# A change to a kernel

A Trainium2 kernel in raw Bass. Each change is traced through the code before it is run; then its result is given, and at the end why.

## The inputs

From the reference program:

~~~python
kernel_name = 'mk_sandwich_d2_jaxref_r4_47f5c3'
~~~

The reference program's inputs, by name, type and shape:

~~~text
L0_attn_x: float32 [8, 1024, 256]
L0_attn_W_qkv: float32 [256, 768]
L0_attn_b_qkv: float32 [768]
L0_attn_W_proj: float32 [256, 256]
L0_attn_b_proj: float32 [256]
L0_ffn_weight: float32 [256, 256]
L0_ffn_disha: float32 [64, 256]
L1_attn_ln1_g: float32 [256]
L1_attn_ln1_b: float32 [256]
L1_attn_Wq: float32 [256, 1024]
L1_attn_Wk: float32 [256, 1024]
L1_attn_Wv: float32 [256, 1024]
L1_attn_Wo: float32 [1024, 256]
L1_attn_ln2_g: float32 [256]
L1_attn_ln2_b: float32 [256]
L1_attn_Wf1: float32 [256, 1024]
L1_attn_Wf2: float32 [1024, 256]
L1_ffn_Wg: float32 [256, 8]
L1_ffn_W1: float32 [8, 256, 1024]
L1_ffn_b1: float32 [8, 1024]
L1_ffn_W2: float32 [8, 1024, 256]
L1_ffn_b2: float32 [8, 256]
~~~

## The kernel

This version passes the check below. Parts that the changes do not touch are left out, as marked.

~~~python
import math
from contextlib import ExitStack
import concourse.bass as bass
from concourse import mybir
F32 = mybir.dt.float32
BF16 = mybir.dt.bfloat16
F32R = mybir.dt.float32r
I32 = mybir.dt.int32
U32 = mybir.dt.uint32
ALU = mybir.AluOpType
ACT = mybir.ActivationFunctionType
AX = mybir.AxisListType
P = 128
B, T, D = 8, 1024, 256
N = B * T
CD = D // P
TT = T // P
SPLIT = 4097.0
HALF = 512
EPS = 1e-5
EPS_DEN = 1e-6
NEG = -1e30
LEAST = -3.4e38
H0, DH0 = 16, 16
# ... lines 25 to 29 left out
H1, DH1 = 16, 64
E1 = H1 * DH1
DF = 1024
MF = DF // P
G4 = 4
SUP = T // (G4 * P)
DV = DH1 + 1
E, HE = 8, 1024
# ... lines 38 to 41 left out
RW = D + 4
# ... lines 43 to 48 left out
    def __init__(self, sem, name, slots, units):
        assert units % slots == 0
        self.slots, self.per = slots, units // slots
        self.start = 1 + self.per
        self.full = [sem(f"{name}_full{s}") for s in range(slots)]
        self.evacuated = [sem(f"{name}_evacuated{s}") for s in range(slots)]
# ... lines 55 to 60 left out
    def wait_evacuated(self, eng, b, u):
        eng.wait_ge(self.evacuated[u % self.slots], b * self.per + self.start + u // self.slots + 1)
# ... lines 63 to 68 left out
    def __init__(self, sem, name, per):
        self.sem, self.per, self.at = sem(name), per, 0
# ... lines 71 to 85 left out
def build(nc, x, W_qkv, b_qkv, W_proj, b_proj, weight, disha, g1, be1, Wq, Wk, Wv, Wo, g2, be2,
# ... lines 87 to 93 left out
    with ExitStack() as whole:
        def sb(name, shape, dt=F32):
            return whole.enter_context(nc.sbuf_tensor(name, shape, dt))
        ident = sb("ident", [P, P])
        spot = sb("spot", [P, G4])
        minus_half = sb("minus_half", [P, TT])
# ... lines 100 to 104 left out
        with ExitStack() as ctx:
            psum = [ctx.enter_context(nc.psum_tensor(name, [P, banks, HALF], F32))
                    for name, banks in (("l_general", 3), ("l_scores", 2), ("l_num", 2), ("l_update", 1))]
        with ExitStack() as ctx:
            softmax = softmax_layer(nc, ctx, ident, minus_half, spot, x_rows, W_qkv, b_qkv, W_proj, b_proj,
# ... lines 110 to 124 left out
def constants(nc, ident, minus_half, spot):
    with ExitStack() as ctx:
        made = ctx.enter_context(nc.semaphore("c_made"))
        number = ctx.enter_context(nc.sbuf_tensor("c_number", [P, G4], I32))
        with nc.Block() as block:
            @block.gpsimd
            def _(pool):
# ... lines 132 to 134 left out
                nc.gpsimd.affine_select(out=ident[:, :], in_=ident[:, :], compare_op=ALU.not_equal,
                                        fill=1.0, base=0, pattern=[[-1, P]],
                                        channel_multiplier=1).then_inc(made, 1)
# ... lines 138 to 145 left out
class LayerNorm:
    def __init__(self, nc, sb, sem, name, n, calls, minus_half, on_act=False):
        self.nc, self.n, self.calls, self.minus_half = nc, n, calls, minus_half
        self.on_act = on_act
        self.stats = sb(f"{name}_stats", [P, n, 6])
        self.mean = sb(f"{name}_mean", [P, n])
        self.ve = sb(f"{name}_ve", [P, n])
        self.rstd = sb(f"{name}_rstd", [P, n])
        self.var_ready, self.rstd_ready = sem(f"{name}_var_ready"), sem(f"{name}_rstd_ready")
        if on_act:
            self.shift = sb(f"{name}_shift", [P, n])
# ... lines 157 to 209 left out
def softmax_layer(nc, ctx, ident, minus_half, spot, x_rows, W_qkv, b_qkv, W_proj, b_proj, weight,
                  disha, x2_dram, rows_dram, sums_dram):
    HG = H0 // 4
    PAIRS = H0 // 2
    HB = H0 // 8
# ... lines 215 to 217 left out
    KQ = DH0 * len(QPART)
    KX = KQ + 2
# ... lines 220 to 226 left out
    def sb(name, shape, dt=F32):
        return ctx.enter_context(nc.sbuf_tensor(name, shape, dt))
    def sem(name):
        return ctx.enter_context(nc.semaphore(name))
    psum_r = ctx.enter_context(nc.psum_tensor("a_scores", [P, 3, 2, HALF], F32))
# ... lines 232 to 249 stand in the diff
    v_aug = sb("v_aug", [P, TT, H0 * DV0 + 32 - DV0])
    x_res = sb("x_res", [P, TT, D])
    att = sb("att", [P, TT, D])
    yT = sb("yT", [P, CD, T])
# ... lines 254 to 264 stand in the diff
    nm_hi = sb("nm_hi", [32, P], F32R)
    nm_lo = sb("nm_lo", [32, P], F32R)
    load = sem("a_weights_loaded")
    made = sem("a_masks_made")
    turned = sem("a_weight_turned")
    filled = sem("a_constants_filled")
# ... lines 271 to 277 stand in the diff
        @block.sync
        def _(sp):
# ... lines 280 to 287 stand in the diff
            sp.dma_start(bias_v[:, :], b_qkv[2 * D:3 * D].partition_broadcast(P)).then_inc(load, 16)
            sp.dma_start(bias_p[:, :], b_proj.partition_broadcast(P)).then_inc(load, 16)
            sp.dma_start(w_proj[:, :, :], W_proj.rearrange("(c p) n -> p c n", p=P)
                         ).then_inc(load, 16)
            for n in range(2 * HB):
                for g in range(2):
                    for h2 in range(2):
                        at = n * P + g * 64
                        src = b_qkv[at:at + 64].rearrange("(r h d) -> h d r", h=2, d=DH0)[h2]
# ... lines 297 to 303 stand in the diff
            nc.vector.memset(empty[:, :, 0:D], 0.0).then_inc(filled, 1)
            nc.vector.memset(empty[:, :, D + 1:RW], 0.0).then_inc(filled, 1)
            assert SPARE == G4
            nc.vector.tensor_scalar(empty[:, :, NUMBER], spot[:, :], float(N), None,
                                    ALU.add).then_inc(filled, 1)
            nc.vector.memset(one[:, :], 1.0).then_inc(filled, 1)
            dve.wait_ge(filled, 1)
            heads = v_aug[:, :, 0:H0 * DV0].rearrange("p j (h d) -> p j h d", d=DV0)
            nc.vector.memset(heads[:, :, :, DH0:DV0], 1.0).then_inc(filled, 1)
            dve.wait_ge(x_loaded, 16)
            for j in range(TT):
                last = nc.vector.bn_stats(ln_h.stats[:, j, :], x_in[:, j, :])
            chain_h.mark(last)
# ... lines 317 to 337 stand in the diff
            pool.wait_ge(made, 1)
            nc.gpsimd.affine_select(out=mask[:, HALF - P:HALF], in_=mask[:, HALF - P:HALF],
                                    compare_op=ALU.is_ge, fill=NEG, base=0, pattern=[[-1, P]],
                                    channel_multiplier=1).then_inc(made, 1)
            pool.wait_ge(made, 2)
            for h2 in range(2):
                rows = slice(64 * h2 + 32, 64 * h2 + 64)
                nc.gpsimd.memset(k_st[rows, :, :].bitcast(F32), 1.0).then_inc(made, 1)
                pool.wait_ge(made, 3 + h2)
# ... lines 347 to 350 left out
        def _(act):
            ln_h.wait_power(act, 0, 0)
            for j in range(TT):
                last = ln_h.apply(j, x_in[:, j, :], x_in[:, j, :])
                if j % 2 == 1:
                    last.then_inc(head_norm, 1)
# ... lines 357 to 363 stand in the diff
                                               weight_sb[:, o, c * P:(c + 1) * P], ident[:, :])
            last.then_inc(turned, 1)
    UNIT_AT = {1: ("YT", 0), 2: ("YT", 1), 3: ("END", 0), 4: ("YT", 2), 5: ("YT", 3),
               6: ("P", 0), 7: ("P", 1), 8: ("N", 1), 9: ("P", 2), 10: ("P", 3),
               11: ("OUT", 0), 12: ("T1", 0), 13: ("T1", 1), 14: ("OUT", 1), 15: ("T1", 2),
               16: ("T1", 3), 17: ("QK", 0), 18: ("QK", 1), 19: ("QK", 2), 20: ("N", 2),
# ... lines 370 to 401 left out
    T_SEQ = ([("END", 0)] + [("YT", i) for i in range(4)] + [("P", i) for i in range(4)] +
# ... lines 403 to 408 left out
    GU_LAST = g_units(0, False, True)
    GU_AFTER = {what: len(GU_LAST) + i for i, what in enumerate(T_SEQ)}
# ... lines 411 to 413 left out
    G = Ring(sem, "a_general", 1, PER_G)
# ... lines 415 to 425 left out
    x2_stored, res_loaded = sem("a_x2_stored"), sem("a_residual_loaded")
# ... lines 427 to 432 stand in the diff
    def cuts(k):
        return k // NSEG * len(CUT) + CUT.index(k % NSEG) + 1
    FOURS = SLOTS // P // SPARE
    PER = FOURS // B
    ZEROED = 16 * (B + FOURS + 1)
# ... lines 438 to 445 left out
    def of_sync(sp, prepare):
# ... lines 447 to 490 left out
        def turn(b, U, with_head, with_tail, more, prepare=None):
# ... lines 492 to 513 left out
            sp.dma_start(x_res[:, :, :], of_batch(xv, b)).then_inc(res_loaded, 16)
# ... lines 515 to 520 left out
        for f in range(B * PER, FOURS):
            sp.dma_start(zv[f], fours).then_inc(zeroed, 16)
        sp.dma_start(sums_dram[N:N + SPARE * P, :].rearrange("(q p) d -> p q d", p=P),
                     empty[:, :, 0:D]).then_inc(zeroed, 16)
        for b in range(1, B - 2):
            turn(b, GU_TURN, True, True, True)
        turn(B - 2, GU_TURN, True, True, False)
# ... lines 528 to 541 stand in the diff
                last = nc.tensor.transpose(psum_g[:, j * P:(j + 1) * P], of(src, j, c),
                                           ident[:, :])
# ... lines 544 to 546 left out
        def two_tiles(i, lhs, rhs):
            for jj in range(2):
                j = 2 * i + jj
                for c in range(CD):
# ... lines 551 to 556 stand in the diff
            u = U[what]
            if name == "T1":
                pe.wait_ge(head_norm, b * 4 + 2 * (i // CD) + 2)
            elif name == "T2":
                pe.wait_ge(tail_norm, b * 4 + 2 * (i // CD) + 2)
            elif name in ("OUT", "END"):
                v = i if name == "OUT" else 2 * HG - 1
# ... lines 564 to 576 left out
            elif name == "N":
                par = i % 2
                last = nc.tensor.matmul(psum_g[0:32, 0:P],
                                        mx[:, par, :, :, :].rearrange("p h r j -> p (h r j)"),
# ... lines 581 to 593 stand in the diff
                last = two_tiles(i, yT, w_ffn)
            last.then_inc(G.full[0], 1)
        def maxima(b, r, U, mk, pair):
# ... lines 597 to 601 left out
            for h2 in range(2):
                rows = slice(64 * h2, 64 * h2 + KQ)
# ... lines 604 to 608 left out
        def scores(b, U, k, pair):
# ... lines 610 to 614 left out
            for h2 in range(2):
                rows = slice(64 * h2, 64 * h2 + KX)
# ... lines 617 to 675 left out
        def wait_last_unit():
            G.wait_evacuated(pe, B - 1, GU_AFTER["F", 3])
        return last_values, last_unit, wait_last_unit
    def of_scalar(act, prepare):
        def take(b, r, U, what):
            name, i = what
            half, c = i // CD, i % CD
            if name == "QK":
                m, qk, half = i // 4, i // 2 % 2, i % 2
# ... lines 685 to 688 left out
                last = nc.scalar.activation(parts[:, qk, 1, half * HALF:(half + 1) * HALF].bitcast(F32),
                                            psum_g[:, :], ACT.Identity,
                                            bias=bias_qk[:, qk * HB + m:qk * HB + m + 1],
                                            scale=SCALE if qk == 0 else 1.0)
# ... lines 693 to 699 stand in the diff
                    last = nc.scalar.copy(att[:, 2 * i:2 * i + 2, :],
                                          psum_g[:, :].rearrange("p (j d) -> p j d", j=2))
            last.then_inc(G.evacuated[0], 1)
        def exponentials(b, RU, k, pair):
# ... lines 704 to 708 left out
            nc.scalar.activation(probs[:, k % 3, 2 * pair:2 * pair + 2, 0:w],
                                 psum_r[:, R.slot(u), :, 0:w],
                                 ACT.Exp).then_inc(R.evacuated[R.slot(u)], 1)
# ... lines 712 to 716 left out
        def tail_apply(b, call, i):
            ln_t.wait_power(act, b, call)
# ... lines 719 to 744 left out
    def of_gpsimd(pool, prepare):
        ones = one[:, :].broadcast_to([P, HALF])
        heads = v_aug[:, :, 0:H0 * DV0].rearrange("p j (h d) -> p j h d", d=DV0)
        def split(b, r, U, i):
            m, qk, half = i // 4, i // 2 % 2, i % 2
            cols = slice(half * HALF, (half + 1) * HALF)
# ... lines 751 to 769 left out
        def cut(b, RU, k):
# ... lines 771 to 774 left out
            nc.gpsimd.affine_select(out=p, in_=p, compare_op=ALU.is_ge, fill=0.0, base=0,
                                    pattern=[[0, 4], [1, P]],
                                    channel_multiplier=-1).then_inc(probs_cut, 1)
# ... lines 778 to 806 left out
        def before():
            for i in range(4):
                split(0, 0, GU_BEFORE, i)
            G.wait_evacuated(pool, 0, GU_BEFORE["V", 3])
# ... lines 811 to 815 left out
        def last_power(call):
            ln_t.power(pool, B - 1, call)
        def last_adds(call):
            if call == 0:
                pool.wait_ge(res_loaded, B * 16)
            for i in range(4):
# ... lines 822 to 827 stand in the diff
            hg, (j, k0, k1) = mk // NSEG % HG, PIECES[mk % NSEG]
            u, w, par = U["M", mk, pair], k1 - k0, mk // NSEG % 2
# ... lines 830 to 841 left out
            last.then_inc(R.evacuated[R.slot(u)], 1)
# ... lines 843 to 847 left out
        def minus(b, hg, r, u, before=None):
# ... lines 849 to 854 left out
            nc.vector.scalar_tensor_tensor(out=nm_lo[:, :], in0=psum_g[0:32, 0:P], scalar=-1.0,
                                           in1=nm_hi[:, :].bitcast(F32), op0=ALU.mult,
                                           op1=ALU.subtract).then_inc(G.evacuated[0], 1)
# ... lines 858 to 860 left out
        def invert(b, r, u):
            G.wait_full(dve, r, u)
            o = psum_g[:, :].rearrange("p (j h d) -> p j h d", j=4, h=4)
            nc.vector.reciprocal(rden[:, :, :, :], o[:, :, :, DH0:DV0]).then_inc(rden_ready, 1)
        def divide(b, r, u, v):
# ... lines 866 to 869 left out
            nc.vector.tensor_tensor(out.rearrange("p j (h d) -> p j h d", h=4), o[:, :, :, 0:DH0],
                                    rden[:, :, :, :].broadcast_to([P, 4, 4, DH0]), ALU.mult
                                    ).then_inc(G.evacuated[0], 1)
        def with_bias(r, u, out, bias):
            G.wait_full(dve, r, u)
            nc.vector.tensor_tensor(
# ... lines 876 to 885 stand in the diff
                minus(b, i % HG, r, u, r * 2 + (i - 1) // 2 + 1)
            elif name == "P":
# ... lines 888 to 894 left out
        def tail_statistics(b, r, U, call, tiles):
            src = x_res if call == 1 else att
            if call == 0:
                G.wait_evacuated(dve, r, U["P", tiles[-1] // 2])
            elif call == 1:
                dve.wait_ge(x1_ready, b * 4 + tiles[-1] // 2 + 1)
            else:
                G.wait_evacuated(dve, r, U["F", tiles[-1] // 2])
# ... lines 903 to 907 left out
        def head_statistics(b, tiles):
            dve.wait_ge(x_loaded, b * 16 + 16)
            for j in tiles:
                last = nc.vector.bn_stats(ln_h.stats[:, j, :], x_in[:, j, :])
# ... lines 912 to 918 stand in the diff
                more = mk < NK or with_head
                what = UNIT_AT.get(k - 1)
                if what and what[0] in ON_DVE and kept(what, with_head, with_tail):
                    of = (b - 1 if what[0] in TAIL_UNITS else
                          b + 1 if what[0] in HEAD_UNITS or what == ("N", 4) else b)
# ... lines 924 to 950 left out
                if with_tail and k in TAIL_SUM:
                    ln_t.sum_second(dve, b - 1, chain_t)
                if prepare is not None:
                    prepare(k)
        def summed(ln, b, chain):
            ln.sum_first(dve, b, chain)
# ... lines 957 to 962 stand in the diff
                for pair in range(2):
# ... lines 964 to 969 left out
        last = B - 1
# ... lines 971 to 983 left out
        def wait_zeroed():
            dve.wait_ge(zeroed, ZEROED)
# ... lines 986 to 990 left out
def linear_layer(nc, softmax, psum, ident, minus_half, spot, x2_dram, g1, be1, Wq, Wk, Wv, Wo,
                 g2, be2, Wf1, Wf2, Wg, x3_dram, rows_dram, W1, W2, raw_e, e_loaded):
    NP = H1 // 2
    NG = H1 // 4
    ME = E1 // P
# ... lines 996 to 999 left out
    EW = 32
# ... lines 1001 to 1022 left out
    with ExitStack() as ctx:
        def sem(name):
            return ctx.enter_context(nc.semaphore(name))
        R = 3
        psum_g, psum_a, psum_n = psum[0], psum[1], psum[2]
# ... lines 1028 to 1043 stand in the diff
        w_raw = at(W_AT + PART, "l_w_qkv_raw", [P, 3, CD, E1])
        sb = after(SMALL_AT)
        wg = sb("l_wg", [P, CD, EW])
        affine = sb("l_affine", [P, CD, 4])
        keep = sb("l_keep", [P, P], BF16)
        ones = sb("l_ones", [P, P], BF16)
        den = sb("l_den", [P, 2, 2, 4])
        index = sb("l_index", [P, E])
        best = sb("l_best", [P, 2, G4])
        which = sb("l_which", [P, 2, G4])
        picked = sb("l_picked", [P, 2, G4, E], BF16)
        both = sb("l_both", [P, G4, E], BF16)
        base = sb("l_base", [P, E])
        one = sb("l_one", [P, 1])
# ... lines 1058 to 1077 stand in the diff
        kept = sb("l_kept", [P, 2, G4])
        gap = sb("l_gap", [P, G4])
# ... lines 1080 to 1098 stand in the diff
        flat_k = kt[:, :, :].rearrange("p j (a n) -> p (j a) n", n=HALF)
        turned2, hidden = flat_k[:, 2:4, :], flat_k[:, 4:8, :]
        TMP = 4
        nT2_parts = {"hi": nT2_hi, "lo": nT2_lo}
# ... lines 1103 to 1108 left out
        load = sem("l_weights_loaded")
        raw_loaded = [sem(f"l_raw_weights_loaded{n}") for n in range(3)]
        made = sem("l_mask_made")
        MADE = 5 + E
        filled = sem("l_constants_filled")
# ... lines 1114 to 1117 left out
        G = Ring(sem, "l_general", R, N_ALL)
# ... lines 1119 to 1165 left out
        with nc.Block() as block:
            @block.sync
            def _(sp):
# ... lines 1169 to 1171 left out
                def load_parts():
# ... lines 1173 to 1181 left out
                    sp.dma_start(wg[:, :, 0:E], Wg.rearrange("(c p) n -> p c n", p=P)).then_inc(load, 16)
# ... lines 1183 to 1191 left out
                def group(g, b, s, U, first, last):
# ... lines 1193 to 1202 left out
                    if last:
                        sp.dma_start(x2[:, :, :], of_group(x2v, g)).then_inc(x2_loaded[1], 16)
# ... lines 1205 to 1218 stand in the diff
                store(NGR - 1)
                sp.wait_ge(x3_stored, NGR * 16)
            @block.tensor
            def _(pe):
# ... lines 1223 to 1230 left out
                def by_feature(g, u, m):
                    cols = slice(m * P, (m + 1) * P)
                    G.wait_free(pe, g, u)
                    terms = [(c, a, "hi") for c in range(CD) for a in ("hi", "lo")]
# ... lines 1235 to 1244 left out
                def feed_out(g, u, i):
                    G.wait_free(pe, g, u)
                    for jj in range(2):
                        j = 2 * i + jj
                        terms = [(m, a, b) for m in range(MF)
# ... lines 1250 to 1257 left out
                def attention_out(g, u, i):
                    G.wait_free(pe, g, u)
                    for jj in range(2):
                        j = 2 * i + jj
                        terms = [(m, a, b) for m in range(ME)
# ... lines 1263 to 1268 left out
                def score(g, d):
                    j = d // 2
                    cols = slice(j * P, (j + 1) * P)
                    for h2 in range(2):
                        A.wait_free(pe, g, 2 * d + h2)
                    for i in range(4):
                        for h2 in range(2):
                            p, rows = d % 2 * 4 + i, slice(64 * h2, 64 * h2 + 64)
# ... lines 1277 to 1293 left out
                def split_product(out, lhs, rhs):
                    terms = [(c, a, b) for c in range(CD)
# ... lines 1296 to 1345 left out
                def product(g, U, i):
                    u, cols = U["QK"] + i, slice(i % NP * P, (i % NP + 1) * P)
# ... lines 1348 to 1354 left out
                def wait_products(g, U):
                    for u in range(U["QK"] + NQK - R, U["QK"] + NQK):
                        G.wait_evacuated(pe, g, u)
# ... lines 1358 to 1601 left out
            def _(pool):
# ... lines 1603 to 1605 left out
                        nc.gpsimd.tensor_tensor(nT1["lo"][:, c, :], whole[:, c, :],
                                                nT1["hi"][:, c, :].bitcast(F32),
                                                ALU.subtract).then_inc(lo_ready, 1)
# ... lines 1609 to 1640 left out
                def group(g, b, s, U, first, last_group):
# ... lines 1642 to 1659 left out
                    if not last_group:
                        low(g + 1)
# ... lines 1662 to 1679 stand in the diff
                    pool.wait_ge(w_hi, n)
                    nc.gpsimd.tensor_tensor(w["lo"][:, :, :], raw_w[:, :, :], w["hi"][:, :, :].bitcast(F32),
                                            ALU.subtract).then_inc(w_lo, 1)
                last_power, last_adds, wait_turned = softmax["gpsimd"](pool, first_powers)
                last_power(0)
                wait_turned()
                nc.gpsimd.memset(state[:, :, :], 0.0).then_inc(cleared, 1)
# ... lines 1687 to 1698 left out
            def _(dve):
# ... lines 1700 to 1730 left out
                        nc.vector.tensor_copy(nT1["hi"][:, c, :], whole[:, c, :]).then_inc(hi_ready, 1)
# ... lines 1732 to 1734 left out
                        nc.vector.tensor_tensor(nT1["lo"][:, c, :], whole[:, c, :],
                                                nT1["hi"][:, c, :].bitcast(F32),
                                                ALU.subtract).then_inc(lo_ready, 1)
# ... lines 1738 to 1853 left out
                        nc.vector.tensor_tensor(oT["lo"][at],
                                                psum_g[:, G.slot(u), :].rearrange("p (m q) -> p m q", m=4),
                                                oT["hi"][at].bitcast(F32),
                                                ALU.subtract).then_inc(G.evacuated[G.slot(u)], 1)
# ... lines 1858 to 1885 left out
                    nc.vector.tensor_copy(w["hi"][:, :, :], raw_w[:, :, :]).then_inc(w_hi, 1)
                STATS_AT = {1: (0,), 2: (1,), 3: (2, 3)}
                def begin_first(U):
# ... lines 1889 to 1893 left out
                    nc.vector.memset(v_aug[:, :, :, DH1:DV], 1.0).then_inc(filled, 1)
# ... lines 1895 to 1906 left out
                def group(g, b, s, U, first, last_group):
                    if first:
                        begin_first(U)
                    else:
# ... lines 1911 to 1917 stand in the diff
                            high_late(2, raw_f[0], wf1, 32)
                        if not last_group and n in FIRST_NORMS:
                            first_norms(g + 1, b + s, 1 - s, FIRST_NORMS.index(n))
# ... lines 1921 to 1931 left out
                        if n == NCH - 1:
                            den_chain.wait(dve, g)
                            nc.vector.tensor_tensor(
# ... lines 1935 to 1937 left out
                                den[:, n % 2, 1, :].rearrange("p (h a) -> p h a", a=1).broadcast_to(
                                    [P, 4, DH1]), ALU.mult).then_inc(NUM.evacuated[NUM.slot(n)], 1)
                        if not first:
                            route(g - 1, n, 1)
                        if n % 2 == 1:
# ... lines 1943 to 1946 left out
                            for h2 in range(2):
                                rows, cols = slice(64 * h2, 64 * h2 + 64), slice(h2 * DV, h2 * DV + DV)
# ... lines 1949 to 1972 left out
                        nc.vector.tensor_tensor(nT2_parts["lo"][:, c, :], turned2[:, c, :],
                                                nT2_hi[:, c, :].bitcast(F32),
                                                ALU.subtract).then_inc(split_lo, 1)
                    for m in range(MF + 1):
                        if m < MF:
                            G.wait_evacuated(dve, g, U["F1"] + m)
                            nc.vector.tensor_copy(hT["hi"][:, m, :], hidden[:, m % TMP, :]
                                                  ).then_inc(split_hi, 1)
                        if m > 0:
                            dve.wait_ge(split_hi, g * NSPLIT + CD + m)
                            nc.vector.tensor_tensor(hT["lo"][:, m - 1, :], hidden[:, (m - 1) % TMP, :],
                                                    hT["hi"][:, m - 1, :].bitcast(F32), ALU.subtract).then_inc(split_lo, 1)
                    add_a3(g, s, U["F2"])
                def high_weights(n):
                    dve.wait_ge(raw_loaded[n], 16)
                    nc.vector.tensor_copy(part_of(w_qkv["hi"], n), part_of(w_raw, n)).then_inc(w_hi, 1)
                def low_weights(n):
                    dve.wait_ge(w_hi, n + 1)
                    nc.vector.tensor_tensor(part_of(w_qkv["lo"], n), part_of(w_raw, n),
                                            part_of(w_qkv["hi"], n).bitcast(F32),
                                            ALU.subtract).then_inc(w_lo, 1)
                def apply_first(call):
# ... lines 1995 to 1997 left out
                    for j in range(G4):
                        last = nc.vector.tensor_scalar(dst[:, j, :], src[:, j, :], ln1.rstd[:, j:j + 1],
# ... lines 2000 to 2005 stand in the diff
                        first_norms(0, 0, 0, 3 + (39, 40, 42).index(k))
                    elif k in (37, 44):
                        apply_first((37, 44).index(k))
                    elif k in (32, 38, 43):
# ... lines 2010 to 2017 stand in the diff
                dve.wait_ge(made, MADE)
                groups(dve, group)
                for part in range(8):
                    last_norms(NGR - 1, 1, part)
# ... lines 2022 to 2032 left out
def experts(nc, ident, rows_dram, raw, raw_loaded, W1, b1, W2, b2, sums_dram, x3_dram, held,
            x3_held):
    MH = HE // P
# ... lines 2036 to 2040 left out
    PAIRS = (("hi", "hi"), ("hi", "lo"), ("lo", "hi"))
# ... lines 2042 to 2058 left out
    with ExitStack() as ctx:
        def sb(name, shape, dt=F32):
            return ctx.enter_context(nc.sbuf_tensor(name, shape, dt))
        def sem(name):
            return ctx.enter_context(nc.semaphore(name))
# ... lines 2064 to 2066 left out
        w = {part: sb(f"e_weights_{part}", [P, 2, NW, HALF], F32R) for part in ("hi", "lo")}
        b1_sb = sb("e_b1", [P, 2, MH])
        b2_sb = sb("e_b2", [P, 2, D])
        rows = sb("e_rows", [P, 2, 4, RW])
# ... lines 2071 to 2076 left out
        rT = {part: sb(f"e_rT_{part}", [P, 2, CD, HALF], F32R) for part in ("hi", "lo")}
        hT = {part: sb(f"e_hT_{part}", [P, 2, MH, HALF], F32R) for part in ("hi", "lo")}
# ... lines 2079 to 2088 left out
        made = sem("e_constants_made")
# ... lines 2090 to 2273 left out
                    nc.vector.tensor_copy(hT["hi"][:, q % 2, m, 0:n], whole[:, what[3], 0:n]
                                          ).then_inc(h_hi, 1)
# ... lines 2276 to 2279 left out
                        nc.vector.tensor_tensor(w["lo"][:, q, m, :], raw[:, m, :],
                                                w["hi"][:, q, m, :].bitcast(F32),
                                                ALU.subtract).then_inc(lo_ready, 1)
# ... lines 2283 to 2287 left out
                        nc.vector.tensor_tensor(rT["lo"][:, q % 2, m, 0:n], psum_t[:, m, 0:n],
                                                rT["hi"][:, q % 2, m, 0:n].bitcast(F32),
                                                ALU.subtract).then_inc(TU.evacuated[m], 1)
                        return
                    dve.wait_ge(h_hi, i * (NQ * MH) + q * MH + m + 1)
                    nc.vector.tensor_tensor(hT["lo"][:, q % 2, m, 0:n], whole[:, what[3], 0:n],
                                            hT["hi"][:, q % 2, m, 0:n].bitcast(F32),
                                            ALU.subtract).then_inc(lo_ready, 1)
# ... lines 2296 to 2356 left out
def combine(nc, minus_half, sums_dram, x3_dram, held, x3_loaded, out_rows):
    NG = N // P // G4
    LNS, LOADS = 3, 4
    with ExitStack() as ctx:
        def sb(name, shape, dt=F32):
            return ctx.enter_context(nc.sbuf_tensor(name, shape, dt))
        def sem(name):
            return ctx.enter_context(nc.semaphore(name))
# ... lines 2365 to 2449 left out
~~~

## The check

Each version is built for the chip and then run in the instruction-level simulator with its race detector on. The run must end, and the outputs must be finite and agree with the reference within bounds. A version can fail by a data race, a semaphore race, a deadlock, NaN or inf, wrong values, a read of memory that it has not written, or a refusal by the build. The simulator fills memory that was never written with NaN and refuses most reads of bytes that still belong to an earlier tile.

## Change 1, to the kernel above

~~~diff
--- before.py
+++ after.py
@@ -232,18 +232,14 @@
     psum_o = ctx.enter_context(nc.psum_tensor("a_out", [P, HALF], F32))
     psum_g = ctx.enter_context(nc.psum_tensor("a_general", [P, HALF], F32))
     x_in = sb("x_in", [P, TT, D])
-    xnT = sb("xnT", [P, CD, T])
+    xnT = {part: sb(f"xnT_{part}", [P, CD, T], F32R) for part in ("hi", "lo")}
     parts = sb("parts", [P, 2, 2, T], F32R)
     v_new = sb("v_new", [P, TT, D])
-    w_qkv = sb("w_qkv", [P, CD, 3 * D])
+    w_qkv = {part: sb(f"w_qkv_{part}", [P, CD, 3 * D], F32R) for part in ("hi", "lo")}
+    PRODUCTS = (("hi", "hi"), ("lo", "hi"), ("hi", "lo"))
     bias_v = sb("bias_v", [P, D])
     bias_qk = sb("bias_qk", [P, 2 * HB])
     ln_h = LayerNorm(nc, sb, sem, "a_ln_head", TT, 1, minus_half, on_act=True)
-    sb("a_place_front", [P, 168])
-    ln_t = LayerNorm(nc, sb, sem, "a_ln_tail", TT, 3, minus_half, on_act=True)
-    rden = sb("rden", [P, 4, 4, 1])
-    one = sb("one", [P, 1])
-    sb("a_place_small", [P, 408])
     q_st = sb("q_st", [P, PAIRS, T], F32R)
     k_st = sb("k_st", [P, PAIRS, T], F32R)
     probs = sb("probs", [P, 3, 4, HALF])
@@ -254,11 +250,12 @@
     w_proj = sb("w_proj", [P, CD, D])
     w_ffn = sb("w_ffn", [P, CD, D])
     bias_p = sb("bias_p", [P, D])
+    ln_t = LayerNorm(nc, sb, sem, "a_ln_tail", TT, 3, minus_half, on_act=True)
+    rden = sb("rden", [P, 4, 4, 1])
+    one = sb("one", [P, 1])
     mask = sb("mask", [P, HALF])
-    sb("a_place_weights", [P, D])
     y = sb("y_att", [P, TT, D])
     oT = sb("oT", [P, 2, HALF])
-    sb("a_place_state", [P, 16])
     empty = sb("empty_row", [P, SPARE, RW])
     mx = sb("mx", [P, 2, 2, 2, TT])
     mxb = sb("mxb", [P, 2, 2, 2, TT // 2])
@@ -271,7 +268,7 @@
     x_loaded = sem("a_x_loaded")
     head_norm = sem("a_head_norm_applied")
     chain_h = Chain(sem, "a_head_chain", 3)
-    w_raw = x_res[:, :, :].rearrange("p j d -> p (j d)")[:, 0:CD * 2 * D].rearrange(
+    w_raw = x_res[:, :, :].rearrange("p j d -> p (j d)")[:, 0:CD * 3 * D].rearrange(
         "p (c n) -> p c n", c=CD)
     weight_sb, disha_sb = att[:, 0:CD, :], att[:, CD, :]
     with nc.Block() as block:
@@ -280,8 +277,7 @@
             sp.dma_start(x_in[:, :, :], x_rows[0:T, :].rearrange("(j p) d -> p j d", p=P)
                          ).then_inc(x_loaded, 16)
             w_view = W_qkv.rearrange("(c p) n -> p c n", p=P)
-            sp.dma_start(w_raw, w_view[:, :, 0:2 * D]).then_inc(load, 16)
-            sp.dma_start(w_qkv[:, :, 2 * D:3 * D], w_view[:, :, 2 * D:3 * D]).then_inc(load, 16)
+            sp.dma_start(w_raw, w_view).then_inc(load, 16)
             sp.dma_start(weight_sb, weight.rearrange("(c p) n -> p c n", p=P)).then_inc(load, 16)
             for a in range(2):
                 sp.dma_start(att[64 * a:64 * a + 64, CD, :], disha).then_inc(load, 16)
@@ -297,7 +293,7 @@
                         lo = 64 * g + 32 * h2
                         sp.dma_start(bias_qk[lo:lo + 32, n:n + 1], src,
                                      allow_slow_non_contiguous=True).then_inc(load, 16)
-            sp.wait_ge(load, 16 * (8 + 8 * HB))
+            sp.wait_ge(load, 16 * (7 + 8 * HB))
         @block.vector
         def _(dve):
             nc.vector.memset(v_aug[:, :, :], 0.0).then_inc(filled, 1)
@@ -317,21 +313,33 @@
             ln_h.sum_first(dve, 0, chain_h)
             ln_h.sum_second(dve, 0, chain_h)
             ln_h.sum_third(dve, 0, chain_h)
-            dve.wait_ge(load, 16 * (8 + 8 * HB))
+            dve.wait_ge(load, 16 * (7 + 8 * HB))
             nc.vector.tensor_scalar(bias_qk[:, 0:HB], bias_qk[:, 0:HB], SCALE, None,
                                     ALU.mult).then_inc(filled, 1)
+            def placed(part, c, cols):
+                return w_qkv[part][:, c, cols].rearrange("p (h d r) -> p r h d", h=2, d=DH0)
+            def given(c, cols):
+                return w_raw[:, c, cols].rearrange("p (r h d) -> p r h d", h=2, d=DH0)
             for c in range(CD):
                 for g in range(2 * 2 * HB):
                     cols = slice(g * 64, (g + 1) * 64)
-                    nc.vector.tensor_copy(
-                        w_qkv[:, c, cols].rearrange("p (h d r) -> p r h d", h=2, d=DH0),
-                        w_raw[:, c, cols].rearrange("p (r h d) -> p r h d", h=2, d=DH0)
-                        ).then_inc(filled, 1)
+                    nc.vector.tensor_copy(placed("hi", c, cols), given(c, cols)).then_inc(filled, 1)
+                nc.vector.tensor_copy(w_qkv["hi"][:, c, 2 * D:3 * D], w_raw[:, c, 2 * D:3 * D]
+                                      ).then_inc(filled, 1)
+            dve.wait_ge(filled, 7 + (4 * HB + 1) * CD)
+            for c in range(CD):
+                for g in range(2 * 2 * HB):
+                    cols = slice(g * 64, (g + 1) * 64)
+                    nc.vector.tensor_tensor(placed("lo", c, cols), given(c, cols),
+                                            placed("hi", c, cols).bitcast(F32), ALU.subtract).then_inc(filled, 1)
+                nc.vector.tensor_tensor(w_qkv["lo"][:, c, 2 * D:3 * D], w_raw[:, c, 2 * D:3 * D],
+                                        w_qkv["hi"][:, c, 2 * D:3 * D].bitcast(F32), ALU.subtract
+                                        ).then_inc(filled, 1)
             dve.wait_ge(turned, 1)
             for c in range(CD):
                 nc.vector.tensor_tensor(w_ffn[:, c, :], psum_r[:, 0, c, 0:D], disha_sb,
                                         ALU.add).then_inc(filled, 1)
-            dve.wait_ge(filled, 7 + 4 * HB * CD + CD)
+            dve.wait_ge(filled, 7 + 2 * (4 * HB + 1) * CD + CD)
         @block.gpsimd
         def _(pool):
             nc.gpsimd.memset(mask[:, :], 0.0).then_inc(made, 1)
@@ -357,7 +365,7 @@
             act.wait_ge(head_norm, TT // 2)
         @block.tensor
         def _(pe):
-            pe.wait_ge(load, 16 * (8 + 8 * HB))
+            pe.wait_ge(load, 16 * (7 + 8 * HB))
             for c in range(CD):
                 for o in range(CD):
                     last = nc.tensor.transpose(psum_r[:, 0, c, o * P:(o + 1) * P],
@@ -427,6 +435,7 @@
     v_copied = sem("a_v_copied")
     rden_ready = sem("a_denominators_ready")
     zeroed = sem("a_rows_zeroed")
+    turned_hi = sem("a_turned_high")
     probs_cut = sem("a_probs_cut")
     cut_begun = masking = sem("a_masking_begun")
     CUT = [n for n in range(NSEG) if SEGS[n][2] == SEGS[n][0] * P]
@@ -528,14 +537,12 @@
         turn(B - 1, GU_LAST, False, True, False, prepare)
         def wait_scores():
             sp.wait_ge(pv_done, B * NK + PV0)
-        def wait_products():
-            G.wait_evacuated(sp, B - 1, GU_AFTER["F", 3])
         def store_last():
             store_x2(B - 1)
         def wait_stored():
             sp.wait_ge(x2_stored, B * 16)
             sp.wait_ge(zeroed, ZEROED)
-        return wait_scores, wait_products, store_last, wait_stored
+        return wait_scores, store_last, wait_stored
     def of_tensor(pe, prepare):
         def four_turned(src, of, c):
             for j in range(4):
@@ -551,6 +558,15 @@
                     last = nc.tensor.matmul(psum_g[:, jj * D:(jj + 1) * D],
                                             lhs[:, c, j * P:(j + 1) * P], rhs[:, c, :],
                                             start=(c == 0), stop=(c == CD - 1))
+            return last
+        def two_tiles_split(i, lhs, rhs):
+            for jj in range(2):
+                j = 2 * i + jj
+                terms = [(c, a, w) for c in range(CD) for a, w in PRODUCTS]
+                for t, (c, a, w) in enumerate(terms):
+                    last = nc.tensor.matmul(psum_g[:, jj * D:(jj + 1) * D],
+                                            lhs[a][:, c, j * P:(j + 1) * P], rhs[w][:, c, :],
+                                            start=(t == 0), stop=(t == len(terms) - 1))
             return last
         def unit(b, r, U, what):
             name, i = what
@@ -581,13 +597,14 @@
                                         ident[:, :], start=True, stop=True)
             elif name == "QK":
                 m, qk, half = i // 4, i // 2 % 2, i % 2
-                for c in range(CD):
+                terms = [(c, a, x) for c in range(CD) for a, x in PRODUCTS]
+                for t, (c, a, x) in enumerate(terms):
                     last = nc.tensor.matmul(psum_g[:, :],
-                                            w_qkv[:, c, qk * D + m * P:qk * D + (m + 1) * P],
-                                            xnT[:, c, half * HALF:(half + 1) * HALF],
-                                            start=(c == 0), stop=(c == CD - 1))
+                                            w_qkv[a][:, c, qk * D + m * P:qk * D + (m + 1) * P],
+                                            xnT[x][:, c, half * HALF:(half + 1) * HALF],
+                                            start=(t == 0), stop=(t == len(terms) - 1))
             elif name == "V":
-                last = two_tiles(i, xnT, w_qkv[:, :, 2 * D:3 * D])
+                last = two_tiles_split(i, xnT, {part: w_qkv[part][:, :, 2 * D:3 * D] for part in w_qkv})
             elif name == "P":
                 last = two_tiles(i, yT, w_proj)
             elif name == "F":
@@ -693,7 +710,9 @@
             else:
                 G.wait_full(act, r, U[what])
                 if name == "T1":
-                    last = nc.scalar.copy(xnT[:, c, half * HALF:(half + 1) * HALF], psum_g[:, :])
+                    nc.scalar.copy(xnT["hi"][:, c, half * HALF:(half + 1) * HALF], psum_g[:, :]
+                                   ).then_inc(turned_hi, 1)
+                    return
                 elif name in ("YT", "T2"):
                     last = nc.scalar.copy(yT[:, c, half * HALF:(half + 1) * HALF], psum_g[:, :])
                 elif name == "F":
@@ -822,6 +841,7 @@
                 add(B - 1, i, call)
         def wait_turned():
             G.wait_evacuated(pool, B - 1, GU_AFTER["END", 0])
+            pool.wait_ge(zeroed, ZEROED)
         return last_power, last_adds, wait_turned
     def of_vector(dve, prepare):
         def reduce(b, r, U, mk, pair):
@@ -876,10 +896,17 @@
                 out, psum_g[:, :].rearrange("p (j n) -> p j n", j=2),
                 bias[:, :].rearrange("p (a n) -> p a n", a=1).broadcast_to([P, 2, D]),
                 ALU.add).then_inc(G.evacuated[0], 1)
+        def low_turned(b, i):
+            dve.wait_ge(turned_hi, b * 4 + i + 1)
+            at = (slice(None), i % CD, slice(i // CD * HALF, (i // CD + 1) * HALF))
+            nc.vector.tensor_tensor(xnT["lo"][at], psum_g[:, :], xnT["hi"][at].bitcast(F32),
+                                    ALU.subtract).then_inc(G.evacuated[0], 1)
         def take(b, r, U, what):
             name, i = what
             u = U[what]
-            if name in ("OUT", "END"):
+            if name == "T1":
+                low_turned(b, i)
+            elif name in ("OUT", "END"):
                 invert(b, r, u)
                 divide(b, r, u, i if name == "OUT" else 2 * HG - 1)
             elif name == "N":
@@ -912,7 +939,7 @@
             if tiles[-1] == TT - 1:
                 chain_h.at = 0
                 chain_h.mark(last)
-        ON_DVE = ("OUT", "END", "N", "P", "V")
+        ON_DVE = ("OUT", "END", "N", "P", "V", "T1")
         def turn(b, U, RU, with_head, with_tail, prepare=None):
             for k in range(NK):
                 n, mk = k % NSEG, k + LM
@@ -957,6 +984,8 @@
             ln.sum_second(dve, b, chain)
             ln.sum_third(dve, b, chain)
         def before():
+            for i in range(4):
+                low_turned(0, i)
             for i in range(4):
                 with_bias(0, GU_BEFORE["V", i], v_new[:, 2 * i:2 * i + 2, :], bias_v)
             for mk in range(LM):
@@ -1028,16 +1057,15 @@
         psum_u = psum[3][:, 0, :]
         def at(offset, name, shape, dt=F32):
             return nc.alloc_sbuf_tensor_at(name, shape, dt, offset=offset)
-        def after(offset):
-            free = [offset]
-            def sb(name, shape, dt=F32):
-                here = free[0]
+        class after:
+            def __init__(self, offset):
+                self.start = self.free = offset
+            def __call__(self, name, shape, dt=F32):
+                self.start = self.free
                 size = math.prod(shape[1:]) * (2 if dt == BF16 else 4)
-                free[0] = here + -(-size // 32) * 32
-                return at(here, name, shape, dt)
-            return sb
-        W_AT, SMALL_AT, HEADS_AT, PROBS_AT, TAIL_AT, Y_AT, EMPTY_AT = (17088, 66656, 68288, 133824, 167584,
-                                                                       200352, 212704)
+                self.free = self.start + -(-size // 32) * 32
+                return at(self.start, name, shape, dt)
+        W_AT, SMALL_AT, TAIL_AT, END_AT = 17088, 66240, 179200, 211968
         PART = 4 * 3 * CD * E1
         w_qkv = {"hi": at(W_AT, "l_w_qkv_hi", [P, 3, CD, E1], F32R),
                  "lo": at(W_AT + PART, "l_w_qkv_lo", [P, 3, CD, E1], F32R)}
@@ -1058,20 +1086,37 @@
         row = sb("l_row", [P, 2, G4])
         token = sb("l_token", [P, G4])
         ln1 = LayerNorm(nc, sb, sem, "l_ln1", G4, 2, minus_half, on_act=True)
-        sb = after(HEADS_AT)
         x2 = sb("l_x2", [P, G4, D])
         norm = sb("l_norm", [P, G4, D])
         a3 = sb("l_a3", [P, 2, G4, D])
-        wo = {"hi": sb("l_wo_hi", [P, ME, D], F32R), "lo": sb("l_wo_lo", [P, ME, D], F32R)}
-        qT = sb("l_qT", [P, NP, HALF])
-        kT = sb("l_kT", [P, NP, HALF])
-        raw_o = at(HEADS_AT + 24576, "l_wo_raw", [P, ME, D])
-        hT = {"hi": at(HEADS_AT + 32768, "l_hT_hi", [P, MF, HALF], F32R),
-              "lo": at(HEADS_AT + 49152, "l_hT_lo", [P, MF, HALF], F32R)}
-        sb = after(PROBS_AT)
+        def split_place(name, shape, other_name, other_shape):
+            part = sb(name, shape, F32R)
+            return part, at(sb.start, other_name, other_shape)
+        wo = {"hi": sb("l_wo_hi", [P, ME, D], F32R)}
+        wo["lo"], raw_o = split_place("l_wo_lo", [P, ME, D], "l_wo_raw", [P, ME, D])
+        hT = {}
+        hT["hi"], qT = split_place("l_hT_hi", [P, MF, HALF], "l_qT", [P, NP, HALF])
+        hT["lo"], kT = split_place("l_hT_lo", [P, MF, HALF], "l_kT", [P, NP, HALF])
+        o = sb("l_o", [P, 2, E1])
+        rows = sb("l_rows", [P, G4, RW])
+        nT1_lo = at(sb.start, "l_nT1_lo", [P, CD, HALF], F32R)
         v_aug = sb("l_v", [P, G4, H1, DV])
         kt = sb("l_k", [P, G4, E1])
-        nT2_lo = at(PROBS_AT + 4 * G4 * H1 * DV, "l_nT2_lo", [P, CD, HALF], F32R)
+        nT2_lo = at(sb.start, "l_nT2_lo", [P, CD, HALF], F32R)
+        assert sb.free <= TAIL_AT
+        sb = after(TAIL_AT)
+        wf1 = {"hi": sb("l_wf1_hi", [P, CD, DF], F32R)}
+        wf1["lo"], raw_f1 = split_place("l_wf1_lo", [P, CD, DF], "l_wf1_raw", [P, CD, DF])
+        wf2 = {"hi": sb("l_wf2_hi", [P, MF, D], F32R)}
+        wf2["lo"], raw_f2 = split_place("l_wf2_lo", [P, MF, D], "l_wf2_raw", [P, MF, D])
+        raw_f = (raw_f1, raw_f2)
+        assert sb.free <= END_AT
+        sb = after(END_AT)
+        scores = sb("l_scores_kept", [P, 2, 2, 4, P])
+        nT2 = at(END_AT + 4096, "l_nT2", [P, CD, HALF])
+        nT2_hi = at(END_AT + 4096, "l_nT2_hi", [P, CD, HALF], F32R)
+        state = sb("l_state", [P, NP, 2 * DV])
+        nT1 = {"hi": sb("l_nT1_hi", [P, CD, HALF], F32R), "lo": nT1_lo}
         lg = sb("l_logits", [P, G4, E])
         t0 = sb("l_route", [P, 2, G4, E])
         to = sb("l_to", [P, 2, G4], I32)
@@ -1080,19 +1125,6 @@
         ex_gap = sb("l_exp_gap", [P, G4])
         total = sb("l_gate_total", [P, G4])
         ln2 = LayerNorm(nc, sb, sem, "l_ln2", G4, 1, minus_half)
-        sb = after(TAIL_AT)
-        wf1 = {"hi": sb("l_wf1_hi", [P, CD, DF], F32R), "lo": sb("l_wf1_lo", [P, CD, DF], F32R)}
-        wf2 = {"hi": sb("l_wf2_hi", [P, MF, D], F32R), "lo": sb("l_wf2_lo", [P, MF, D], F32R)}
-        raw_f = (at(TAIL_AT + 8192, "l_wf1_raw", [P, CD, DF]), at(TAIL_AT + 24576, "l_wf2_raw", [P, MF, D]))
-        sb = after(Y_AT)
-        scores = sb("l_scores_kept", [P, 2, 2, 4, P])
-        state = sb("l_state", [P, NP, 2 * DV])
-        nT2 = at(Y_AT + 4096, "l_nT2", [P, CD, HALF])
-        nT2_hi = at(Y_AT + 4096, "l_nT2_hi", [P, CD, HALF], F32R)
-        sb = after(EMPTY_AT)
-        nT1 = {"hi": sb("l_nT1_hi", [P, CD, HALF], F32R), "lo": at(EMPTY_AT + 4096, "l_nT1_lo", [P, CD, HALF], F32R)}
-        rows = sb("l_rows", [P, G4, RW])
-        o = sb("l_o", [P, 2, E1])
         ln3 = LayerNorm(nc, sb, sem, "l_ln3", G4, 2, minus_half)
         assert MF == ME
         oT = {"hi": hT["lo"], "lo": hT["hi"]}
@@ -1205,14 +1237,13 @@
                     else:
                         sp.dma_start(x2[:, :, :], of_group(x2v, g + 1)).then_inc(x2_loaded[0], 16)
                         load_again(g, g + 2)
-                wait_scores, wait_products, store_last, wait_stored = softmax["sync"](sp, load_parts)
+                wait_scores, store_last, wait_stored = softmax["sync"](sp, load_parts)
                 wait_scores()
                 load_late(0, raw_o, Wo)
                 sp.wait_ge(a3_ready, 1)
                 sp.dma_start(x2[:, :, :], of_group(x2v, 1)).then_inc(x2_loaded[0], 16)
-                wait_products()
+                store_last()
                 load_late(1, raw_f[1], Wf2)
-                store_last()
                 load_late(2, raw_f[0], Wf1)
                 wait_stored()
                 groups(sp, group)
@@ -1662,18 +1693,21 @@
                     ln2.power(pool, g, 0)
                     if s == 1 and not last_group:
                         nc.gpsimd.memset(state[:, :, :], 0.0).then_inc(cleared, 1)
-                nc.gpsimd.memset(keep[:, :], 1.0).then_inc(made, 1)
-                pool.wait_ge(made, 1)
-                nc.gpsimd.affine_select(out=keep[:, :], in_=keep[:, :], compare_op=ALU.is_ge,
-                                        fill=0.0, base=0, pattern=[[1, P]],
-                                        channel_multiplier=-1).then_inc(made, 1)
-                nc.gpsimd.memset(ones[:, :], 1.0).then_inc(made, 1)
-                nc.gpsimd.memset(one[:, :], 1.0).then_inc(made, 1)
-                nc.gpsimd.memset(base[:, :], -1.0).then_inc(made, 1)
-                for e in range(E):
-                    nc.gpsimd.memset(index[:, e:e + 1], float(e - E)).then_inc(made, 1)
-                pool.wait_ge(made, MADE)
+                def make_constants():
+                    nc.gpsimd.memset(keep[:, :], 1.0).then_inc(made, 1)
+                    pool.wait_ge(made, 1)
+                    nc.gpsimd.affine_select(out=keep[:, :], in_=keep[:, :], compare_op=ALU.is_ge,
+                                            fill=0.0, base=0, pattern=[[1, P]],
+                                            channel_multiplier=-1).then_inc(made, 1)
+                    nc.gpsimd.memset(ones[:, :], 1.0).then_inc(made, 1)
+                    nc.gpsimd.memset(one[:, :], 1.0).then_inc(made, 1)
+                    nc.gpsimd.memset(base[:, :], -1.0).then_inc(made, 1)
+                    for e in range(E):
+                        nc.gpsimd.memset(index[:, e:e + 1], float(e - E)).then_inc(made, 1)
+                    pool.wait_ge(made, MADE)
                 def first_powers(k):
+                    if k == 30:
+                        make_constants()
                     if k in (36, 43):
                         ln1.power(pool, 0, (36, 43).index(k))
                 def low_weights(n, raw_w, w):
@@ -1911,7 +1945,7 @@
                         begin(g, s, U)
                     for n in range(NCH):
                         j, g4 = n // NG, n % NG
-                        if first and n == 4:
+                        if first and n == 6:
                             high_late(1, raw_f[1], wf2, 32)
                         if first and n == 8:
                             wait_stored()
@@ -2000,6 +2034,9 @@
                                                        ln1.shift[:, j:j + 1], ALU.mult, ALU.add)
                     last.then_inc(ready, 1)
                 def first_group(k):
+                    if k == 14:
+                        nc.vector.tensor_copy(token[:, :], spot[:, :]).then_inc(filled, 1)
+                        nc.vector.memset(wg[:, :, :], 0.0).then_inc(filled, 1)
                     if k in (33, 34, 35):
                         first_norms(0, 0, 0, k - 33)
                     elif k in (39, 40, 42):
@@ -2010,8 +2047,6 @@
                         high_weights((32, 38, 43).index(k))
                     elif k in (36, 41, 45):
                         low_weights((36, 41, 45).index(k))
-                nc.vector.tensor_copy(token[:, :], spot[:, :]).then_inc(filled, 1)
-                nc.vector.memset(wg[:, :, :], 0.0).then_inc(filled, 1)
                 (last_attended, last_divide, last_bias, last_statistics, wait_zeroed,
                  wait_stored) = softmax["vector"](dve, first_group)
                 dve.wait_ge(filled, 2)
~~~

### Trace

1. Hunks, in order.
   - Softmax buffers: `xnT` and `w_qkv` become hi/lo F32R pairs, `ln_t`, `rden` and `one` move, and the `a_place_*` pads go.
   - `w_raw` grows to 3·D; the weight load becomes one DMA and the count 8 becomes 7.
   - DVE set-up: hi copies, a wait, lo subtractions and new `filled` totals.
   - New semaphore `turned_hi`. Sync loses `wait_products`.
   - PE: `two_tiles_split` and three-product QK and V.
   - ACT T1 writes hi only; DVE `low_turned` writes lo and evacuates; "T1" joins `ON_DVE`.
   - `wait_turned` also waits `zeroed`.
   - Linear layer: new offsets 66240, 179200, 211968 and new aliases.
   - SP stores before it loads Wf2; pool constants move to k=30; `high_late(1)` moves from n=4 to n=6; the `token`/`wg` fills move to k=14.

2. Softmax space, in bytes. The old offsets fix the start: 68288 minus the 51200 before `q_st` is 17088. New layout:
   - `x_in` 17088, xnT hi 25280, xnT lo 33472, `parts` 41664, `v_new` 58048.
   - w_qkv hi 66240, lo 72384, `bias_v` 78528, `bias_qk` 79552, ln_h 79584.
   - `q_st` 79904, `k_st` 112672, `probs` 145440, `v_aug` 170016.
   - `x_res` 179200, `att` 187392, `yT` 195584, `w_proj` 203776, `w_ffn` 205824, `bias_p` 207872.
   - ln_t 208896, rden 209216, one 209280, mask 209312, `y` 211360, `oT` 219552, `empty` 223648.
   - mx 227808, mxb 228064, nm_hi 228192, nm_lo 228704 to 229216.
   The Trainium skill's SBUF page gives 224 KiB per partition, 229376. The 16 KiB scratch fits below 17088, so at most 160 bytes remain. It fits.

3. Linear space. The smalls from 66240 take 1504 bytes.
   - x2 67744, norm 71840, a3 75936, wo hi 84128, wo lo/raw 92320, hT hi/qT 100512, hT lo/kT 116896.
   - o 133280, rows/nT1_lo 141472, v_aug 145632, kt/nT2_lo 162272 to 178656. The first assert (179200) holds.
   - wf1 and wf2 fill 179200 to 211968, so the second assert is met exactly.
   - scores 211968, state 220160, nT1 hi 224320, lg 228416, t0 228544, five 32-byte items, ln2 228960, ln3 229152 to 229344.
   The old ln3 also ended at 229344 (212704+4096+4160+8192+192). No overflow appears.

4. Load count. What remains is w_raw, weight, two disha, bias_v, bias_p and w_proj, which is 7. The bias_qk loops give 4·2·2 = 16 = 8·HB. `16 * (7 + 8 * HB)` matches. `w_raw` takes 1536 of x_res's 2048 floats.

5. `filled` in set-up. There are six early increments and bias_qk, so 7. Hi gives (8+1)·2 = 18, so `7 + (4 * HB + 1) * CD` = 25 holds before the first lo subtraction. Lo adds 18 and w_ffn 2; the final wait is 7+36+2. The `placed` view is (h d r) read as r h d: h and d merge and r steps one element. `divide` already gives tensor_tensor three free dims. Shapes agree.

6. T1 hand-over at batch 0. ACT waits for full, writes xnT hi and increments `turned_hi` to 1. DVE waits `b * 4 + i + 1` = 1, reads psum_g and hi, writes lo and increments `G.evacuated[0]`. Could ACT and DVE be in the bank together? The DVE read follows ACT's completion increment, so there is no collision. For i=3 the value is 4; for batch 7 it is 32. `of = ... b + 1 if what[0] in HEAD_UNITS` fits that count. PE's next unit needs the evacuation, which follows both writes, so QK reads finished hi and lo. The old double evacuation is avoided by ACT's `return`.

7. Overwriting xnT for the next batch: ACT's copy waits for T1's full, and PE's matmuls complete in order, so earlier QK/V reads are over. DVE follows ACT. Closed.

8. Could DVE and ACT block each other in `before()`? DVE takes four T1 lows, then V; ACT takes T1 and QK. This follows PE's order. In the turns DVE takes unit k-1 at step k. The ACT loop (lines 712-744) is left out; nothing printed shows ACT needing a later DVE step.

9. The product groups: QK runs t=0 to 5 with start at 0 and stop at 5. V closes the jj=0 group before jj=1 starts in the same bank, so clearing written bits does no harm, as the Trainium skill's PSUM page describes. Both operands are F32R. The dropped lo·lo term is small. The `V` dictionary slices match `rhs[w][:, c, :]`.

10. Linear smalls over the old w_qkv. `wg` at 66240 is zeroed at k=14 of the last turn. Is the softmax w_qkv still read? The last turn has no head, and DVE consumed batch 7's V units in the turn before. Pool's constants come at k=30, after its own split and V work. The DMAs into `affine` and `wg` sit in `load_parts`, whose waits are left out.

11. a3 slot 0 spans 75936 to 80032, touching the first 128 bytes of `q_st` pair 0. The first normalisation, which writes a3 slot 0, is applied at k=37. DVE took OUT 0 around k=12, and that unit follows the first head group's scores on PE. Ordered.

12. raw_o 92320 to 100512 lies on `q_st`, loaded after `wait_scores` with `B * NK + PV0`. nT1_lo now lies on `k_st` pair 7 and 128 bytes of `probs`. Its first write follows PE's transposes in l_general, whose banks are the old a_scores banks. The precise order against the last values is in omitted lines; qT, kT and v already needed that area free.

13. raw_f[1], 203776 to 211968, covers w_proj, w_ffn, bias_p, ln_t, rden, one, mask and 608 bytes of y. `wait_products` covered only the F products, not ln_t. The load now follows `store_last()`, which stores batch 7's x2; its final add depends on F, statistics, power and apply. So the missing wait is subsumed, and ln_t is covered too.

14. Does that new order deadlock? Store needs DVE's statistics, then the sums, ACT's apply and pool's adds. DVE waits for raw Wf2 at n=6, formerly n=4. If the third sum came at or after n=6, or pool took low wf2 before its adds, there would be a cycle. DVE 1921-1931 and pool 1642-1659 are left out. The move to n=6 and `wait_stored()` at n=8 fit sums finishing before n=6. The risk stays open without evidence of a cycle.

15. `state` 220160 to 224320 covers 672 bytes of `empty`, which zeroing DMAs read. The memset follows `wait_turned`, which now has `pool.wait_ge(zeroed, ZEROED)`. The full multiple of 16 means the DMAs are done. nT1 hi covers `empty` too; DVE has `wait_zeroed`. scores covers y and the start of oT, both dead after END and YT.

16. Moved fills: `dve.wait_ge(filled, 2)` still stands after the softmax call, and k=14 occurs before it. Pool waits `MADE` inside `make_constants`, and DVE waits it later. The return tuple of three matches its unpacking.

17. Every count and total closes. The riskiest new access is raw Wf2 over ln_t, mask and y, closed by `store_last()` ahead of `load_late(1, ...)`. The remaining danger is a deadlock between that load and the last tail, with nT1_lo over `k_st` next. The forecast is a pass.

Verdict before the run: it passes the check (chance of passing: 69 in 100).

### Result

The version passed the check. It also gave the right result on a Trainium2 chip.

## Why change 1 passed

A near version failed with a data race:

~~~text
RaceCondition: Single-core race (core 0)
WRITE(l_wf2_raw_272) without proper synchronization with prior op WRITE(a_ln_tail_stats) which is DVE instruction #3262, but this WRITE is only synchronized with DVE instructions through #3259. The current op is SDMA packets on HWDGE queue of SP (qSPDynamicHW) engines 0,1,2,3,4,5,6,7,8,9,10,11,12,13,14,15 (#612 on engine 0).
Prior Instruction I-37183 : DVE BNStats wait:S[a_general_evacuated0]>=394 out=[dt.float32@a_ln_tail_stats_set:[[48, 128], [1, 6]]] in=[dt.float32@att_set:[[2048, 128], [1, 256]]] 
[cut]
~~~

From that version to this one:

~~~diff
--- before.py
+++ after.py
@@ -538,6 +538,4 @@
         def wait_scores():
             sp.wait_ge(pv_done, B * NK + PV0)
-        def wait_products():
-            G.wait_evacuated(sp, B - 1, GU_AFTER["F", 3])
         def store_last():
             store_x2(B - 1)
@@ -545,5 +543,5 @@
             sp.wait_ge(x2_stored, B * 16)
             sp.wait_ge(zeroed, ZEROED)
-        return wait_scores, wait_products, store_last, wait_stored
+        return wait_scores, store_last, wait_stored
     def of_tensor(pe, prepare):
         def four_turned(src, of, c):
@@ -1240,12 +1238,11 @@
                         sp.dma_start(x2[:, :, :], of_group(x2v, g + 1)).then_inc(x2_loaded[0], 16)
                         load_again(g, g + 2)
-                wait_scores, wait_products, store_last, wait_stored = softmax["sync"](sp, load_parts)
+                wait_scores, store_last, wait_stored = softmax["sync"](sp, load_parts)
                 wait_scores()
                 load_late(0, raw_o, Wo)
                 sp.wait_ge(a3_ready, 1)
                 sp.dma_start(x2[:, :, :], of_group(x2v, 1)).then_inc(x2_loaded[0], 16)
-                wait_products()
+                store_last()
                 load_late(1, raw_f[1], Wf2)
-                store_last()
                 load_late(2, raw_f[0], Wf1)
                 wait_stored()
@@ -1949,5 +1946,5 @@
                     for n in range(NCH):
                         j, g4 = n // NG, n % NG
-                        if first and n == 4:
+                        if first and n == 6:
                             high_late(1, raw_f[1], wf2, 32)
                         if first and n == 8:
~~~

The tightest new access is the raw Wf2 load. `split_place("l_wf2_lo", ...)` puts `l_wf2_raw` at 203776 to 211968, and change 1 moves `ln_t` behind `bias_p`, to 208896 to 209216, inside that range. In the kernel before, the two were apart: `ln_t` at 66240, the raw load at `TAIL_AT + 24576` = 192160. There `wait_products()`, which waits for the evacuation of `("F", 3)`, was enough before the load.

The near version kept that wait. The message names the pair: the DMA write of `l_wf2_raw` against DVE BNStats #3262, which writes `a_ln_tail_stats` from `att`, with DVE ordered only through #3259. It is likely a call 2 statistic, since that call waits for the F units and then reads `att`. An evacuation of the product says nothing of the statistics taken afterwards.

The passing version issues `store_last()` before `load_late(1, raw_f[1], Wf2)`. The batch's x2 store needs the final adds, which need the applied norm and so the statistics. The body of `store_x2` is left out; the near version's run and the pass support this chain. The rule that decides is the checker's, from the message: an overwrite must be ordered after each earlier access to those bytes. `if first and n == 6:` takes the cast of Wf2 later, matching the later load; no run shown has n = 4 with the new order.

The trace in hindsight. The forecast was right. Step 13 decided it: `wait_products` covered only the F products, and the load now follows `store_last()`. The near version's message confirms that reading exactly. Step 6 has one false phrase: "The old double evacuation is avoided"; the old T1 gave a single increment, from ACT, so nothing was double. The byte totals of steps 2 and 3, the 7 loads of step 4 and the `filled` value 25 of step 5 recount correctly. Steps 8, 11, 12 and 14 rested on left-out lines. The pass settles, for the simulator, the deadlock doubt of step 14 and the `l_nT1_lo` doubt of step 12. No step placed `l_wf1_raw`, 187392 to 195584, over `att`; its load also follows `store_last()`.

To carry over. When a buffer is moved under the target of a late DMA, list every tensor in the target's byte range and check that the wait before the DMA covers the last access to each; a wait on the evacuation of a product does not cover statistics computed from it later.
